# A change to a kernel

A Trainium2 kernel in raw Bass. Each change is traced through the code before it is run; then its result is given, and at the end why.

## The inputs

From the reference program:

~~~python
kernel_name = 'mk_perceiver_d2_seqx_r2_98d705'
~~~

The reference program's inputs, by name, type and shape:

~~~text
x: float32 [4, 128, 512]
ctx_1024: float32 [4, 2048, 512]
mask_1x1xSxS2_bk0: bool [1, 1, 128, 2048]
L0_xattn_Wq: float32 [512, 512]
L0_xattn_bq: float32 [512]
L0_xattn_Wk: float32 [512, 512]
L0_xattn_bk: float32 [512]
L0_xattn_Wv: float32 [512, 512]
L0_xattn_bv: float32 [512]
L0_xattn_Wo: float32 [512, 512]
L0_xattn_bo: float32 [512]
L0_attn_w_attn: float32 [512, 2056]
L0_attn_w_proj: float32 [1024, 512]
L0_attn_ln_w: float32 [64]
L0_ffn_rw1: float32 [512, 2048]
L0_ffn_rb1: float32 [2048]
L0_ffn_rw2: float32 [2048, 8]
L0_ffn_rb2: float32 [8]
L0_ffn_w1: float32 [8, 512, 2048]
L0_ffn_b1: float32 [8, 2048]
L0_ffn_w2: float32 [8, 2048, 512]
L0_ffn_b2: float32 [8, 512]
L1_xattn_Wq: float32 [512, 512]
L1_xattn_bq: float32 [512]
L1_xattn_Wk: float32 [512, 512]
L1_xattn_bk: float32 [512]
L1_xattn_Wv: float32 [512, 512]
L1_xattn_bv: float32 [512]
L1_xattn_Wo: float32 [512, 512]
L1_xattn_bo: float32 [512]
L1_xattn_gamma: float32 [512]
L1_xattn_beta: float32 [512]
L1_attn_ln_w: float32 [512]
L1_attn_ln_b: float32 [512]
L1_attn_tmk: float32 [512]
L1_attn_tmv: float32 [512]
L1_attn_tmr: float32 [512]
L1_attn_decay_w: float32 [512]
L1_attn_Wk: float32 [512, 512]
L1_attn_Wv: float32 [512, 512]
L1_attn_Wr: float32 [512, 512]
L1_attn_Wo: float32 [512, 512]
L1_ffn_router_w: float32 [512, 8]
L1_ffn_router_b: float32 [8]
L1_ffn_we_gate: float32 [8, 512, 512]
L1_ffn_we_up: float32 [8, 512, 512]
L1_ffn_we_down: float32 [8, 512, 512]
~~~

## The kernel

This version passes the check below. Parts that the changes do not touch are left out, as marked.

~~~python
from contextlib import ExitStack
import numpy as np
import concourse.bass as bass
from concourse import mybir
from concourse.alu_op_type import AluOpType as ALU
ACT = mybir.ActivationFunctionType
AX = mybir.AxisListType
F32 = mybir.dt.float32
F32R = mybir.dt.float32r
U8 = mybir.dt.uint8
U32 = mybir.dt.uint32
P = 128
D = 512
C = D // P
NB = 4
TOK = NB * P
KEYS = 2048
HEADS = 16
HD = D // HEADS
# ... lines 20 to 22 left out
QH, KVH, RD = 16, 8, 64
# ... lines 24 to 27 left out
class Mem:
# ... lines 29 to 32 left out
    def sb(self, name, shape, dt=F32):
        return self.ctx.enter_context(self.nc.sbuf_tensor(f"{self.stage}_{name}", shape, dt))
# ... lines 35 to 41 left out
class Steps:
    def __init__(self, engine, sem, turn=0, per_turn=0):
        self.engine, self.sem, self.base, self.n = engine, sem, turn * per_turn, 0
    def then(self, ins):
        self.mark(ins)
        self.engine.wait_ge(self.sem, self.base + self.n)
# ... lines 48 to 50 left out
    def wait(self):
        self.engine.wait_ge(self.sem, self.base + self.n)
def f32(ap):
    return ap.bitcast(F32)
# ... lines 55 to 58 left out
def keep_busy(pe, k, bank, n):
    for _ in range(2 * n):
        pe.matmul(bank[:, 0:2 * P], k["warm"][:, 0:P], k["warm"][:], start=True, stop=True)
# ... lines 62 to 67 left out
def measure_rows(nc, s, k, x, b, twice=False):
    s.then(nc.vector.bn_stats(k["stats"][:, b, :], x[:, b, :]))
    s.then(nc.vector.bn_aggr(k["mv"][:, b, :], k["stats"][:, b, :]))
    s.mark(nc.vector.tensor_scalar_add(k["ve"][:, 0, b:b + 1], k["mv"][:, b, 1:2], LN_EPS))
    if twice:
        s.mark(nc.vector.tensor_scalar(k["ve"][:, 1, b:b + 1], k["mv"][:, b, 1:2], 1.0 + LN_EPS, LN_EPS * LN_EPS, ALU.mult, ALU.add))
# ... lines 74 to 87 left out
def stage_constants(nc, k):
    with ExitStack() as ctx:
        m = Mem(nc, ctx, "const", k["spent"])
        filled, cut = m.sem("filled"), m.sem("cut")
# ... lines 92 to 109 left out
def after(engine, sem, n):
    if n > 0:
        engine.wait_ge(sem, n)
def stage_cross(nc, k, name, t, L, x, x_in, mask, norm, prefetch):
# ... lines 114 to 121 left out
    LAG = 2
# ... lines 123 to 127 left out
    with ExitStack() as ctx:
        m = Mem(nc, ctx, name, k["spent"])
        wk_hi, wk_lo = (m.sb(n, [P, C * D], F32R) for n in ("wk_hi", "wk_lo"))
        wv_hi, wv_lo = (tile[:, 0, :] for tile in k["home"])
# ... lines 132 to 140 left out
        part, acc = m.sb("part", [P, 2, D]), m.sb("acc", [P, 2, D])
# ... lines 142 to 169 left out
        step, gap_done, wt_done, wn_done, scaled, joined = (sem(s) for s in ("step", "gap_done", "wt_done", "wn_done", "scaled", "joined"))
        a_turned, aT_done, out_made, out_read = (sem(s) for s in ("a_turned", "aT_done", "out_made", "out_read"))
        done, acc_scaled, early_scaled, early_joined, late_joined = (sem(s) for s in ("done", "acc_scaled", "early_scaled", "early_joined", "late_joined"))
        ps = k["ps"]
        S, TB, OB, KV = ps[0:4], ps[4:6], ps[6], ps[7]
        QB = (S[2], OB, TB[1], TB[0])
        YB = (KV, KV, KV, S[3])
# ... lines 177 to 188 left out
        with nc.Block() as block:
# ... lines 190 to 227 left out
            def _(pool):
# ... lines 229 to 233 left out
                def join(g):
# ... lines 235 to 242 left out
                    for j, rows in enumerate((acc[:, b % 2, :], part[:, i % 2, :])):
                        heads = rows.rearrange("p (h d) -> p h d", h=HEADS)
# ... lines 245 to 278 left out
            def _(pe):
# ... lines 280 to 294 left out
                def project_v(g, n):
# ... lines 296 to 302 left out
                    to = TB[at] if at < LAG else KV
# ... lines 304 to 323 left out
                def scores(u):
# ... lines 325 to 330 left out
                    for i, (q_part, k_part) in enumerate(((qhi, khi), (qhi, klo), (qlo, khi))):
                        for h in range(HPT):
                            rows = slice(h * HD, (h + 1) * HD)
# ... lines 334 to 454 left out
            def _(dve):
# ... lines 456 to 491 left out
                def keep_q(c):
# ... lines 493 to 501 left out
                    nc.vector.tensor_tensor(qlo[:, c, :], qf[:, c, :], f32(qhi[:, c, :]), ALU.subtract).then_inc(q_done, 1)
# ... lines 503 to 507 left out
                def max_of(u, h):
# ... lines 509 to 518 left out
                    else:
                        nc.vector.tensor_reduce(into, S[h][:], AX.X, ALU.max, negate=True).then_inc(max_done, 1)
# ... lines 521 to 524 left out
                def keep_output(u):
# ... lines 526 to 532 left out
                    to = acc[:, b % 2, :] if i == 0 else part[:, i % 2, :]
                    dve.wait_ge(o_turned, u + 1)
                    nc.vector.tensor_copy(to[:, o * P:(o + 1) * P], OB[:, P:2 * P]).then_inc(oc_done, 1)
                def join_block(u):
# ... lines 537 to 540 left out
                    nc.vector.tensor_tensor(new.rearrange("p (h d) -> p h d", h=HPT), OB[:, P:2 * P].rearrange("p (h d) -> p h d", h=HPT),
                                            wn[:, 1, o * HPT:(o + 1) * HPT].unsqueeze(2).to_broadcast([P, HPT, HD]), ALU.mult).then_inc(oc_done, 1)
# ... lines 543 to 545 left out
                def fold_max(g):
                    b, i = g // NCH, g % NCH
                    dve.wait_ge(max_done, HPT * C * (g + 1))
                    s.wait()
# ... lines 550 to 553 left out
                    nc.vector.tensor_tensor(gap[:, 0, :], new, old, ALU.subtract).then_inc(gap_done, 1)
                    nc.vector.tensor_tensor(gap[:, 1, :], new, here, ALU.subtract).then_inc(gap_done, 1)
# ... lines 556 to 568 left out
                def finish(b):
                    dve.wait_ge(x_ready, NB)
                    dve.wait_ge(out_made, b + 1)
                    if norm:
                        nc.vector.tensor_tensor(y[b], YB[b][:], bo_row[:], ALU.add).then_inc(out_read, 1)
                    else:
                        nc.vector.tensor_tensor(x[:, b, :], x[:, b, :], YB[b][:], ALU.add).then_inc(out_read, 1)
# ... lines 576 to 651 left out
                if norm:
                    measure_out(2)
                    s.wait()
# ... lines 655 to 657 left out
                    s.wait()
# ... lines 659 to 667 left out
            def _(act):
                def split_wk():
# ... lines 670 to 673 left out
                    nc.scalar.copy(wk_hi[:], wk_raw).then_inc(wk_split, 1)
                def split_first(at):
# ... lines 676 to 678 left out
                    nc.scalar.copy(wv_hi[:, of], wv_raw[:, of]).then_inc(wv_split, FIRST)
                    for c in range(at, at + FIRST):
                        nc.scalar.copy(chi[0][:, c, :], raw[:, c, :]).then_inc(chi_done, 1)
                def high_part(g, c):
# ... lines 683 to 690 left out
                    nc.scalar.copy(chi[g % 2][:, c, :], raw[:, c, :]).then_inc(chi_done, 1)
                def deviations():
                    if x_in is not None:
                        act.wait_ge(var_done, 1)
                    nc.scalar.sqrt(std[:], row_ve).then_inc(std_done, 1)
                def keep_xT():
                    for c in (0, 1):
                        act.wait_ge(x_turned, c + 1)
                        nc.scalar.copy(xT[:, c, :], S[c][:]).then_inc(xT_done, 1)
                def high_k(g, o):
                    act.wait_ge(k_made, C * g + o + 1)
                    nc.scalar.activation(khi[:, g % 2, o, :], KV[:], ACT.Identity, bias=bk_col[:, o:o + 1]).then_inc(khi_done, 1)
                def keep_v(g, n):
# ... lines 704 to 713 left out
                    nc.scalar.copy(v[:, at % VR, :], (TB[at] if at < LAG else KV)[:]).then_inc(v_done, 1)
                def exponent(u, h):
# ... lines 716 to 721 left out
                    nc.scalar.activation(pr[:, u % 2, h, :], S[h][:], ACT.Exp, bias=nmax[:, b % 2, i, at:at + 1],
                                         scale=-1.0 if masked else 1.0,
                                         accum_out=den[:, b % 2, i, at:at + 1]).then_inc(exp_done, 1)
                def keep_turned(u, n):
                    act.wait_ge(p_turned, T4 * u + n + 1)
                    after(act, pv_made, u)
                    nc.scalar.copy(pt[:, n, :], TB[1][:]).then_inc(pt_act, 1)
                def keep_output(u):
                    act.wait_ge(pv_made, u + 1)
                    nc.scalar.copy(oT[:, u % 2, :], OB[:, 0:P]).then_inc(oT_done, 1)
# ... lines 732 to 737 left out
                def keep_a(b, half):
                    act.wait_ge(a_turned, 2 * b + half + 1)
                    after(act, out_made, b)
                    for c in (0, 1):
                        at = 2 * half + c
                        src = TB[half][:, c * P:(c + 1) * P] if b == NB - 1 else OB[:, (2 + c) * P:(3 + c) * P]
                        nc.scalar.activation(aT[:, at, :], src, ACT.Identity, bias=bv_col[:, at:at + 1]).then_inc(aT_done, 1)
# ... lines 745 to 749 left out
                deviations()
# ... lines 751 to 801 left out
def stage_retention(nc, k, t, x, x_out, slots, prefetch):
    QD, KD = QH * RD, KVH * RD
    WIDE = QD + 2 * KD + KVH
    ROT = QH + KVH
    NPJ = WIDE // D + 1
    with ExitStack() as ctx:
# ... lines 808 to 810 left out
        wp = m.sb("wp", [P, 2 * C, D])
        rot = m.sb("rot", [P, 2, RD])
        lnw = m.sb("lnw", [P, 1])
        causal = m.sb("causal", [P, P])
        upto = m.sb("upto", [P, P])
        later = m.sb("later", [P, P])
# ... lines 817 to 819 left out
        qkr = m.sb("qkr", [P, ROT, RD])
        qks = m.sb("qks", [P, ROT, RD])
        qr = m.sb("qr", [P, QH, RD])
# ... lines 823 to 829 stand in the diff
        um, ru = m.sb("um", [P, QH]), m.sb("ru", [P, QH])
# ... lines 831 to 837 stand in the diff
        S = {}
# ... lines 839 to 852 stand in the diff
                for g in (4, 2, 3):
                    n = min(D, WIDE - g * D)
                    sp.dma_start(w[:, :, (g - 2) * D:(g - 2) * D + n], t["L0_attn_w_attn"][:, :, g * D:g * D + n]).then_inc(w_in[g], 16)
                sp.dma_start(rot[:], t["rotary"]).then_inc(S["const_in"], 16)
                for i in range(P // RD):
                    sp.dma_start(lnw[i * RD:(i + 1) * RD, :], t["L0_attn_ln_w"].rearrange("(d o) -> d o", o=1),
                                 allow_slow_non_contiguous=True).then_inc(S["lnw_in"], 16)
                sp.dma_start(wp[:], t["L0_attn_w_proj"]).then_inc(S["wp_in"], 16)
                sp.wait_ge(S["zero"], 1)
                sp.dma_start(slots.rearrange("(i p) d -> p i d", p=P), zero[:].to_broadcast([P, slots.shape[0] // P, D])) \
# ... lines 863 to 869 stand in the diff
                        sp.wait_ge(S["res"], b + 1)
                        sp.dma_start(x_out[b], x[:, b, :]).then_inc(S["stored"], 16)
                    sp.wait_ge(S["stored"], 16 * NB)
            @block.gpsimd
            def _(pool):
                clear_spent(nc, k["spent"])
                nc.gpsimd.memset(vx[:, :, :, RD:RD + 1], 1.0).then_inc(S["filled"], 1)
                nc.gpsimd.memset(zero[:], 0.0).then_inc(S["zero"], 1)
                nc.gpsimd.affine_select(out=causal[:], in_=k["ones"][:], compare_op=ALU.is_ge, fill=0.0, base=0,
                                        pattern=[[-1, P]], channel_multiplier=1).then_inc(S["filled"], 1)
                nc.gpsimd.affine_select(out=upto[:], in_=k["ones"][:], compare_op=ALU.is_ge, fill=0.0, base=0,
                                        pattern=[[1, P]], channel_multiplier=-1).then_inc(S["filled"], 1)
                nc.gpsimd.affine_select(out=later[:], in_=k["ones"][:], compare_op=ALU.is_gt, fill=0.0, base=0,
                                        pattern=[[-1, P]], channel_multiplier=1).then_inc(S["filled"], 1)
            @block.tensor
            def _(pe):
                def turn_x(b):
                    pe.wait_ge(S["xn"], b + 1)
                    for c in range(C):
                        last = pe.transpose(ps[b][:, c * P:(c + 1) * P], xn[:, b, c * P:(c + 1) * P], k["ident"][:])
# ... lines 890 to 896 stand in the diff
                        elif b == 0:
                            pe.wait_ge(w_in[g], 16)
                        else:
# ... lines 900 to 903 left out
                        if at >= 2:
                            pe.wait_ge(S["proj_read"], b * NPJ + at - 1)
                        for c in range(C):
                            last = pe.matmul(ps[5 + at % 2][:, 0:n], xT[:, b, c, :], early[g][:, c, :] if g < 2 else w[:, c, (g - 2) * D:(g - 2) * D + n],
# ... lines 908 to 914 stand in the diff
                            pe.wait_ge(S["rotated"], 3 * b + 2)
                        if i == 1:
                            pe.wait_ge(S["proj_read"], (b + 1) * NPJ)
                        if i == 2:
                            pe.wait_ge(S["rotated"], 3 * b + 3)
                            pe.wait_ge(S["qk_copied"], 3 * b + 1)
                        for j in range(4):
                            at = ((i % 2) * 4 + j) * P
# ... lines 923 to 934 stand in the diff
                    pe.wait_ge(S["xT"], NB)
                    for r in range(2):
                        for h in range(KVH):
# ... lines 938 to 940 left out
                def multiply_values(b, i):
                    pe.wait_ge(S["a_copied"], 4 * b + i + 1)
                    for h in range(4 * i, 4 * i + 4):
                        last = pe.matmul(ps[i][:, (h % 4) * (RD + 1):(h % 4 + 1) * (RD + 1)], aT[:, h, :],
                                         vx[:, b, h // 2, :], start=True, stop=True)
# ... lines 946 to 951 stand in the diff
                        if i >= 2:
                            pe.wait_ge(S["a_copied"], 4 * b + i - 1)
                        for j in range(4):
                            last = pe.transpose(ps[4 + i % 2][:, j * P:(j + 1) * P], s_abs[:, i * 4 + j, :], k["ident"][:])
                        last.then_inc(S["a_turned"], 1)
                        if b == NB - 1 and i > 0:
# ... lines 958 to 983 stand in the diff
                    turn_x(b)
                turn_qk(0)
                sum_decay(0)
                for b in range(NB):
                    scores(b)
                    if b + 1 < NB:
# ... lines 990 to 1003 stand in the diff
                def keep_xT(b):
# ... lines 1005 to 1011 stand in the diff
                    src = ps[5 + at % 2]
                    if g < 3:
                        ins = nc.scalar.copy(qk[:, g * 8:(g + 1) * 8, :], src[:].rearrange("p (h d) -> p h d", d=RD))
                    elif g == 3:
                        ins = nc.scalar.copy(vx[:, b, :, 0:RD], src[:].rearrange("p (h d) -> p h d", d=RD))
# ... lines 1017 to 1025 stand in the diff
                    for i in range(3):
                        act.wait_ge(S["qk_turned"], 3 * b + i + 1)
                        dst = (qT if i < 2 else kT)[:, (i % 2) * 4:(i % 2 + 1) * 4, :].rearrange("p h t -> p (h t)")
                        nc.scalar.copy(dst, ps[4 + i % 2][:]).then_inc(S["qk_copied"], 1)
                def decays(b):
                    for i in range(2):
                        act.wait_ge(S["decay_made"], 2 * b + i + 1)
                        nc.scalar.activation(decay[:, i * 4:(i + 1) * 4, :].rearrange("p h s -> p (h s)"), ps[6 + i][:],
                                             ACT.Exp, scale=0.5).then_inc(S["decay_exp"], 1)
                def magnitudes(b):
                    for r in range(2):
                        act.wait_ge(S["scores"], 2 * b + r + 1)
                        nc.scalar.activation(s_abs[:, r * KVH:(r + 1) * KVH, :], ps2[r][:].rearrange("p (h s) -> p h s", s=P), ACT.Abs,
                                             scale=float(RD) ** -0.5).then_inc(S["abs"], 1)
# ... lines 1040 to 1042 left out
                def keep_a_part(b, i):
                    act.wait_ge(S["a_turned"], 4 * b + i + 1)
                    nc.scalar.copy(aT[:, i * 4:(i + 1) * 4, :].rearrange("p h t -> p (h t)"), ps[4 + i % 2][:]).then_inc(S["a_copied"], 1)
# ... lines 1046 to 1048 left out
                def last_squares():
                    for i in range(4):
                        if i % 2 == 0:
                            act.wait_ge(S["r_ready"], NB + i // 2)
                        for h in range(4 * i, 4 * i + 4):
                            last = nc.scalar.activation(s_abs[:, h, :], u[:, h, :], ACT.Square, scale=ru[:, h:h + 1])
                        last.then_inc(S["squared"], 1)
                        if i > 0:
                            keep_a_part(NB - 1, i - 1)
                    keep_a_part(NB - 1, 3)
                def weigh_output(half):
# ... lines 1060 to 1072 stand in the diff
                early, final = slice(0, NB - 1), slice(NB - 1, NB)
                nc.scalar.sqrt(std[:, early], ve[:, early]).then_inc(S["std"], 1)
# ... lines 1075 to 1084 stand in the diff
                decays(0)
                for b in range(NB):
                    more = b + 1 < NB
# ... lines 1088 to 1098 stand in the diff
                        deviations(b - 1, 0, QH)
# ... lines 1100 to 1109 stand in the diff
                        keep_qk(b + 1)
# ... lines 1111 to 1119 stand in the diff
                s = Steps(dve, S["lstep"])
                def normalise(b):
                    nc.vector.tensor_scalar(xn[:, b, :], x[:, b, :], mv[:, b, 0:1], rstd[:, b:b + 1],
                                            ALU.subtract, ALU.mult).then_inc(S["xn"], 1)
                def turn_pairs(heads):
                    n = heads.stop - heads.start
                    pairs = qk[:, heads].rearrange("p h (i e) -> p h i e", e=2)
                    spairs = qks[:, heads].rearrange("p h (i e) -> p h i e", e=2)
                    sinp = rot[:, 1, :].rearrange("p (i e) -> p i e", e=2)
                    s.mark(nc.vector.tensor_tensor(qkr[:, heads], qk[:, heads], rot[:, 0:1, :].to_broadcast([P, n, RD]), ALU.mult))
                    for e in range(2):
                        sin_e = sinp[:, :, e].unsqueeze(1).to_broadcast([P, n, RD // 2])
                        s.mark(nc.vector.tensor_tensor(spairs[:, :, :, e], pairs[:, :, :, 1 - e], sin_e, ALU.mult))
                def open_gate():
# ... lines 1134 to 1146 stand in the diff
                    dve.wait_ge(S["proj_read"], 3)
                    turn_pairs(slice(0, QH))
                    dve.wait_ge(S["e_gate"], 1)
                    nc.vector.tensor_scalar_add(gate[:, 3, :], gate[:, 2, :], 1.0).then_inc(S["gate_1"], 1)
                    s.wait()
                    for r in range(2):
                        mine = slice(r * KVH, (r + 1) * KVH)
                        nc.vector.tensor_tensor(qr[:, r:QH:2, :], qkr[:, mine], qks[:, mine], ALU.add).then_inc(S["rotated"], 1)
                    cut_decay(0)
                    dve.wait_ge(S["proj_read"], 4)
                    turn_pairs(slice(QH, ROT))
                    s.wait()
# ... lines 1159 to 1188 stand in the diff
                    for r in range(2):
                        dve.wait_ge(S["abs"], 2 * b + r + 1)
                        for e in range(2):
                            heads, mine = slice(r * KVH + e, (r + 1) * KVH, 2), slice(r * KVH // 2, (r + 1) * KVH // 2)
                            s.mark(nc.vector.scalar_tensor_tensor(out=u[:, heads, :], in0=s_abs[:, heads, :], scalar=1e-30,
                                                                  in1=decay[:, mine, :], op0=ALU.add, op1=ALU.mult))
                        if b == NB - 1:
                            half = slice(r * KVH, (r + 1) * KVH)
                            s.wait()
                            s.then(nc.vector.tensor_reduce(um[:, half], u[:, half, :], AX.X, ALU.max))
                            nc.vector.reciprocal(ru[:, half], um[:, half]).then_inc(S["r_ready"], 1)
                    if b < NB - 1:
# ... lines 1201 to 1209 stand in the diff
                    for i, four, num in groups:
                        dve.wait_ge(S["num"], 4 * b + i + 1)
                        s.mark(nc.vector.reduce_sum(col[:, 0, four], num[:, :, 0:RD], AX.X))
                        s.mark(nc.vector.tensor_scalar_add(col[:, 1, four], num[:, :, RD], 1e-6))
                    s.wait()
                    s.mark(nc.vector.tensor_scalar(col[:, 2, heads], col[:, 0, heads], 1.0 / RD, None, ALU.mult))
                    s.then(nc.vector.scalar_tensor_tensor(out=col[:, 3, heads], in0=col[:, 1, heads], scalar=1e-9, in1=col[:, 1, heads],
                                                          op0=ALU.mult, op1=ALU.mult))
# ... lines 1218 to 1232 stand in the diff
                def add_output(b):
                    dve.wait_ge(S["out_made"], b + 1)
                    nc.vector.tensor_tensor(x[:, b, :], x[:, b, :], YB[b][:], ALU.add).then_inc(S["res"], 1)
# ... lines 1236 to 1241 left out
                nc.vector.tensor_scalar_add(ve[:, NB - 1:NB], mv[:, NB - 1, 1:2], LN_EPS).then_inc(S["final"], 1)
# ... lines 1243 to 1246 left out
                dve.wait_ge(S["filled"], 4)
                normalise(NB - 1)
                dve.wait_ge(S["const_in"], 16)
                rotate_first()
                for b in range(NB):
# ... lines 1252 to 1271 stand in the diff
def stage_experts(nc, k, name, t, x, x_out, xg, od, layer, prefetch, second):
    HT = HID // P if layer == 0 else C
    GR = HT // C
# ... lines 1275 to 1298 left out
    place = {block: n for n, block in enumerate(stream)}
    ps_of = k["ps"]
    with ExitStack() as ctx:
# ... lines 1302 to 1312 left out
        whi = [k["home"][0]] + [m.sb(f"whi{i + 1}", [P, n, C * D], F32R) for i, n in enumerate(sizes)]
        wlo = [k["home"][1]] + [m.sb(f"wlo{i + 1}", [P, n, C * D], F32R) for i, n in enumerate(sizes)]
# ... lines 1315 to 1345 left out
        part = ob[:, 0, :]
# ... lines 1347 to 1364 left out
        before = m.sb("before", [P, P])
# ... lines 1366 to 1373 left out
        s_ = {n: m.sem(n) for n in ("rw_in", "b_in", "wide", "folds", "xThi", "here", "late_made", "probs", "late_turned", "late_kept", "dstep", "std", "xn", "turned", "xT", "h_made", "h_read", "logits_made",
                                    "logits_kept", "logits", "gap", "e2", "filled", "cut", "taken", "seen", "ranked", "slots", "owners", "scattered",
                                    "we", "we_turned", "weT", "y_made", "y_added", "b1_more", "out", "stored", "summed", "squared", "low_slots", "late_apart", "low_prob", "late_near", "xn_hi", "xn_lo", "xT_late")}
# ... lines 1377 to 1382 left out
        hhi_done, hlo_done, out_made, out_kept = (m.sem(n) for n in ("hhi", "hlo", "out_made", "out_kept"))
# ... lines 1384 to 1387 left out
        ps = k["ps"]
        HB, TB, OB, XB = ps[0:2], ps[2:4], ps[4:6], ps[6]
# ... lines 1390 to 1393 left out
        with nc.Block() as block:
            @block.sync
            def _(sp):
# ... lines 1397 to 1457 left out
                if x_out is not None:
                    for b in range(NB):
                        sp.wait_ge(s_["out"], b + 1)
                        sp.dma_start(x_out[b], x[:, b, :]).then_inc(s_["stored"], 16)
                    sp.wait_ge(s_["stored"], 16 * NB)
            @block.gpsimd
            def _(pool):
                clear_spent(nc, k["spent"])
                nc.gpsimd.memset(rw2_wide, 0.0).then_inc(s_["filled"], 1)
                nc.gpsimd.memset(seen[:, 0, :], 0.0).then_inc(s_["cut"], 1)
                nc.gpsimd.affine_select(out=before[:], in_=k["ones"][:], compare_op=ALU.is_gt, fill=0.0, base=0,
                                        pattern=[[1, P]], channel_multiplier=-1).then_inc(s_["cut"], 1)
                for to, pattern, base in ((number[:], [[1, NE]], 0), (first_slot[:], [[P, NE]], 0),
# ... lines 1471 to 1473 left out
                    nc.gpsimd.iota(to, pattern=pattern, base=base, channel_multiplier=0,
                                   allow_small_or_imprecise_dtypes=True).then_inc(s_["cut"], 1)
                pool.wait_ge(s_["filled"], 1)
# ... lines 1477 to 1480 left out
                for b in range(NB):
                    pool.wait_ge(s_["xn_hi"], b + 1)
                    nc.gpsimd.tensor_tensor(xn_lo[:, b, :], xn[:, b, :], f32(xn_hi[:, b, :]), ALU.subtract).then_inc(s_["xn_lo"], 1)
# ... lines 1484 to 1495 left out
            def _(pe):
# ... lines 1497 to 1545 left out
                pe.wait_ge(s_["cut"], 9)
# ... lines 1547 to 1629 left out
                def turn_h(g):
# ... lines 1631 to 1635 left out
                    to = TB[g % 2] if first else TB[0]
# ... lines 1637 to 1917 left out
                nc.vector.tensor_reduce(fold[:], k["ident"][:].rearrange("p (g e) -> p e g", g=C)[:, 0:NE, :], AX.X, ALU.add) \
# ... lines 1919 to 2019 left out
                        nc.vector.tensor_tensor(k["home"][1][:, n, :], k["land"][i][:], f32(k["home"][0][:, n, :]), ALU.subtract) \
# ... lines 2021 to 2115 left out
def stage_rwkv(nc, k, t, x, x_out, prefetch):
    KINDS = 3
    with ExitStack() as ctx:
# ... lines 2119 to 2143 left out
        ps = k["ps"]
        with nc.Block() as block:
# ... lines 2146 to 2168 left out
            def _(pe):
                def flat(tile, c):
# ... lines 2171 to 2211 left out
            def _(act):
# ... lines 2213 to 2243 left out
                for b in range(NB):
                    nc.scalar.activation(z[:, b, :], x[:, b, :], ACT.Identity, bias=shift[:, b:b + 1],
                                         scale=grow[:, b:b + 1]).then_inc(s_["xz"], 1)
# ... lines 2247 to 2256 left out
            def _(dve):
                s = Steps(dve, s_["dstep"])
                def low_weights(i):
                    dve.wait_ge(s_["whi"], i + 1)
                    nc.vector.tensor_tensor(wlo[i][:], raw[i % 2], f32(whi[i][:]), ALU.subtract).then_inc(s_["wlo"], 1)
# ... lines 2262 to 2316 left out
def build(nc, t, out, stages=99):
# ... lines 2318 to 2321 left out
    with ExitStack() as ctx:
        k = {
            "ident": ctx.enter_context(nc.sbuf_tensor("ident", [P, P], F32)),
            "ones": ctx.enter_context(nc.sbuf_tensor("ones", [P, P], F32)),
            "warm": ctx.enter_context(nc.sbuf_tensor("warm", [P, 2 * P], F32R)),
            "stats": ctx.enter_context(nc.sbuf_tensor("row_stats", [P, NB, 6], F32)),
            "mv": ctx.enter_context(nc.sbuf_tensor("row_mv", [P, NB, 2], F32)),
            "ve": ctx.enter_context(nc.sbuf_tensor("row_ve", [P, 2, NB], F32)),
            "low_mean": ctx.enter_context(nc.sbuf_tensor("low_mean", [P, NB], F32)),
            "row_var": ctx.enter_context(nc.sbuf_tensor("row_var", [P, NB], F32)),
            "home": [ctx.enter_context(nc.sbuf_tensor(n, [P, 2, C * D], F32R)) for n in ("home_hi", "home_lo")],
            "land": [ctx.enter_context(nc.sbuf_tensor(f"land{i}", [P, C * D], F32)) for i in range(2)],
# ... lines 2334 to 2337 left out
            "root": ctx.enter_context(nc.sbuf_tensor("root", [P, 1], F32)),
# ... lines 2339 to 2344 left out
        rows = ctx.enter_context(nc.sbuf_tensor("rows", [P, NB, D], F32))
# ... lines 2346 to 2416 left out
~~~

## The check

Each version is built for the chip and then run in the instruction-level simulator with its race detector on. The run must end, and the outputs must be finite and agree with the reference within bounds. A version can fail by a data race, a semaphore race, a deadlock, NaN or inf, wrong values, a read of memory that it has not written, or a refusal by the build. The simulator fills memory that was never written with NaN and refuses most reads of bytes that still belong to an earlier tile.

## Change 1, to the kernel above

~~~diff
--- before.py
+++ after.py
@@ -823,7 +823,8 @@
         kr = m.sb("kr", [P, KVH, RD])
         vx = m.sb("vx", [P, NB, KVH, RD + 1])
         gate = m.sb("gate", [P, 6, KVH])
-        cut = m.sb("cut", [P, KVH, P])
+        cut_hi, cut_lo = m.sb("cut_hi", [P, KVH, P], F32R), m.sb("cut_lo", [P, KVH, P], F32R)
+        upto_r, step_hi, step_lo = m.sb("upto_r", [P, P], F32R), m.sb("step_hi", [P, KVH], F32R), m.sb("step_lo", [P, KVH])
         decay = m.sb("decay", [P, KVH, P])
         qT, kT = m.sb("qT", [P, KVH, P]), m.sb("kT", [P, KVH // 2, P])
         s_abs, u = m.sb("s_abs", [P, QH, P]), m.sb("u", [P, QH, P])
@@ -831,7 +832,8 @@
         aT = m.sb("aT", [P, QH, P])
         y, yc = m.sb("y", [P, QH, RD]), m.sb("yc", [P, QH, RD])
         col = m.sb("col", [P, 6, QH])
-        yT = m.sb("yT", [P, 2 * C, P])
+        yThi, yTlo = m.sb("yThi", [P, 2 * C, P], F32R), m.sb("yTlo", [P, 2 * C, P], F32R)
+        wphi, wplo = (tile[:].rearrange("p i (c d) -> p (i c) d", d=D) for tile in k["home"])
         mv, ve = k["mv"], k["ve"][:, 0, :]
         std, rstd = m.sb("std", [P, NB]), m.sb("rstd", [P, NB])
         zero = m.sb("zero", [P, 1, D])
@@ -839,14 +841,13 @@
         for n in ("zero", "zeroed", "const_in", "wp_in", "filled", "lstep", "fstep", "bstep", "std", "xn", "xturned", "xT", "proj", "proj_read",
                   "gate_in", "e_gate", "gate_1", "l_gate", "cut", "decay_made", "decay_exp", "rotated", "qk_turned", "qk_copied",
                   "scores", "abs", "r_ready", "squared", "a_turned", "a_copied", "num", "num_read", "yvar", "ystd", "y_ready",
-                  "y_turned", "y_copied", "lnw_in", "wp_done", "sums", "final", "out_made", "res", "stored"):
+                  "y_turned", "y_copied", "y_high", "y_low", "lnw_in", "wp_done", "wp_low", "upto_r", "sums", "final", "out_made", "res", "stored"):
             S[n] = m.sem(n)
         w_in = [m.sem(f"w_in{g}") for g in range(NPJ)]
         ps, ps2 = k["ps"], k["ps2"]
         landings = list(k["landings"])
         YB = [ps[6], ps[6], ps[6], ps[7]]
-        def order(b):
-            return (0, 4, 1, 2, 3) if b == 0 else (0, 1, 2, 3, 4)
+        ORDER = (0, 4, 1, 2, 3)
         with nc.Block() as block:
             @block.sync
             def _(sp):
@@ -863,7 +864,7 @@
                     .then_inc(S["zeroed"], 16)
                 sp.wait_ge(S["zeroed"], 16)
                 for i, src in enumerate(prefetch):
-                    sp.wait_ge(S["proj"], (NB - 1) * NPJ + i + 1)
+                    sp.wait_ge(S["proj"], (NB - 1) * NPJ + ORDER.index(i) + 1)
                     land_next(sp, k, i, src)
                 if x_out is not None:
                     for b in range(NB):
@@ -890,7 +891,7 @@
                     last.then_inc(S["xturned"], 1)
                 def project(b):
                     pe.wait_ge(S["xT"], b + 1)
-                    for at, g in enumerate(order(b)):
+                    for at, g in enumerate(ORDER):
                         n = min(D, WIDE - g * D)
                         if b == 0 and g < 2:
                             pe.wait_ge(k["landed"][g], 16 * landings[g])
@@ -908,7 +909,7 @@
                                              start=(c == 0), stop=(c == C - 1))
                         last.then_inc(S["proj"], 1)
                 def turn_qk(b):
-                    after(pe, S["y_copied"], 2 * (b - 1))
+                    after(pe, S["y_low"], 2 * (b - 1))
                     for i in range(3):
                         flat = (qr if i < 2 else kr)[:].rearrange("p h d -> p (h d)")
                         if i == 0:
@@ -923,12 +924,15 @@
                             last = pe.transpose(ps[4 + i % 2][:, j * P:(j + 1) * P], flat[:, at:at + P], k["ident"][:])
                         last.then_inc(S["qk_turned"], 1)
                 def sum_decay(b):
-                    pe.wait_ge(S["cut"], b + 1)
-                    pe.wait_ge(S["filled"], 4)
+                    pe.wait_ge(S["upto_r"], 1)
                     after(pe, S["res"], b - 1)
-                    for i in range(2):
-                        pe.matmul(ps[6 + i][:], upto[:], cut[:, i * 4:(i + 1) * 4, :].rearrange("p h s -> p (h s)"),
-                                  start=True, stop=True).then_inc(S["decay_made"], 1)
+                    for n, part in enumerate((cut_hi, cut_lo)):
+                        pe.wait_ge(S["cut"], 2 * b + n + 1)
+                        for i in range(2):
+                            last = pe.matmul(ps[6 + i][:], upto_r[:], part[:, i * 4:(i + 1) * 4, :].rearrange("p h s -> p (h s)"),
+                                             start=(n == 0), stop=(n == 1))
+                            if n == 1:
+                                last.then_inc(S["decay_made"], 1)
                 def scores(b):
                     pe.wait_ge(S["qk_copied"], 3 * b + 3)
                     after(pe, S["num_read"], 4 * b)
@@ -946,6 +950,8 @@
                     last.then_inc(S["num"], 1)
                 def numerators(b):
                     for i in range(4):
+                        if b == NB - 1 and i > 0:
+                            keep_busy(pe, k, ps[7], 2)
                         pe.wait_ge(S["squared"], 4 * b + (i + 1 if b == NB - 1 else 4))
                         if i == 1 and b + 1 < NB:
                             pe.wait_ge(S["proj_read"], (b + 2) * NPJ)
@@ -958,26 +964,43 @@
                             multiply_values(b, i - 1)
                     for i in range(3 if b == NB - 1 else 0, 4):
                         multiply_values(b, i)
+                def turn_y(b, i):
+                    flat = y[:].rearrange("p h d -> p (h d)")
+                    pe.wait_ge(S["y_ready"], 2 * b + i + 1)
+                    for j in range(4):
+                        last = pe.transpose(ps[4 + i][:, j * P:(j + 1) * P], flat[:, (i * 4 + j) * P:(i * 4 + j + 1) * P], k["ident"][:])
+                    last.then_inc(S["y_turned"], 1)
+                def multiply_high(b, i):
+                    pe.wait_ge(S["wp_low"], 2)
+                    pe.wait_ge(S["y_copied"], 2 * b + i + 1)
+                    for c in range(4 * i, 4 * i + 4):
+                        pe.matmul(YB[b][:], yThi[:, c, :], wphi[:, c, :], start=(c == 0), stop=False)
+                        last = pe.matmul(YB[b][:], yThi[:, c, :], wplo[:, c, :], start=False, stop=False)
+                    if i == 1:
+                        last.then_inc(S["y_high"], 1)
+                def multiply_low(b, i):
+                    pe.wait_ge(S["y_low"], 2 * b + i + 1)
+                    for c in range(4 * i, 4 * i + 4):
+                        last = pe.matmul(YB[b][:], yTlo[:, c, :], wphi[:, c, :], start=False, stop=(c == 2 * C - 1))
+                    if i == 1:
+                        last.then_inc(S["out_made"], 1)
                 def output(b):
-                    flat = y[:].rearrange("p h d -> p (h d)")
-                    def turn_y(i):
-                        pe.wait_ge(S["y_ready"], 2 * b + i + 1)
-                        for j in range(4):
-                            last = pe.transpose(ps[4 + i][:, j * P:(j + 1) * P], flat[:, (i * 4 + j) * P:(i * 4 + j + 1) * P], k["ident"][:])
-                        last.then_inc(S["y_turned"], 1)
-                    def multiply(i):
-                        pe.wait_ge(S["wp_done"], 2 * C)
-                        pe.wait_ge(S["y_copied"], 2 * b + i + 1)
-                        for c in range(4 * i, 4 * i + 4):
-                            last = pe.matmul(YB[b][:], yT[:, c, :], wp[:, c, :], start=(c == 0), stop=(c == 2 * C - 1))
-                        return last
-                    turn_y(0)
-                    if b < NB - 1:
-                        turn_y(1)
-                    multiply(0)
-                    if b == NB - 1:
-                        turn_y(1)
-                    multiply(1).then_inc(S["out_made"], 1)
+                    turn_y(b, 0)
+                    turn_y(b, 1)
+                    multiply_high(b, 0)
+                    multiply_high(b, 1)
+                    if b == NB - 2:
+                        pe.wait_ge(S["y_low"], 2 * b + 1)
+                        turn_y(NB - 1, 0)
+                    multiply_low(b, 0)
+                    multiply_low(b, 1)
+                def last_output():
+                    b = NB - 1
+                    multiply_high(b, 0)
+                    turn_y(b, 1)
+                    multiply_low(b, 0)
+                    multiply_high(b, 1)
+                    multiply_low(b, 1)
                 turn_x(0)
                 project(0)
                 for b in range(1, NB):
@@ -990,14 +1013,14 @@
                         project(b + 1)
                     else:
                         pe.wait_ge(S["decay_exp"], 2 * NB)
-                        keep_busy(pe, k, ps[7], 13)
+                        keep_busy(pe, k, ps[7], 15)
                     numerators(b)
                     if b > 0:
                         output(b - 1)
                     if b + 1 < NB:
                         turn_qk(b + 1)
                         sum_decay(b + 1)
-                output(NB - 1)
+                last_output()
                 keep_busy(pe, k, ps[4], 8)
             @block.scalar
             def _(act):
@@ -1005,7 +1028,7 @@
                     act.wait_ge(S["xturned"], b + 1)
                     nc.scalar.copy(xT[:, b].rearrange("p c t -> p (c t)"), ps[b][:]).then_inc(S["xT"], 1)
                 def keep_projection(b, g):
-                    at = order(b).index(g)
+                    at = ORDER.index(g)
                     act.wait_ge(S["proj"], b * NPJ + at + 1)
                     if g == 0:
                         after(act, S["rotated"], 3 * b)
@@ -1017,9 +1040,10 @@
                     else:
                         ins = nc.scalar.copy(gate[:, 0, :], src[:, 0:KVH])
                     ins.then_inc(S["proj_read"], 1)
-                def gates(b):
+                def gate_exp(b):
                     act.wait_ge(S["gate_in"], b + 1)
                     nc.scalar.activation(gate[:, 2, :], gate[:, 1, :], ACT.Exp, scale=-1.0).then_inc(S["e_gate"], 1)
+                def gate_log(b):
                     act.wait_ge(S["gate_1"], b + 1)
                     nc.scalar.activation(gate[:, 4, :], gate[:, 3, :], ACT.Ln).then_inc(S["l_gate"], 1)
                 def keep_qk(b):
@@ -1060,13 +1084,15 @@
                     act.wait_ge(S["wp_in"], 16)
                     act.wait_ge(S["lnw_in"], 16 * (P // RD))
                     for c in range(half * C, (half + 1) * C):
-                        nc.scalar.activation(wp[:, c, :], wp[:, c, :], ACT.Identity, scale=lnw[:, 0:1]).then_inc(S["wp_done"], 1)
+                        nc.scalar.activation(wphi[:, c, :], wp[:, c, :], ACT.Identity, scale=lnw[:, 0:1]).then_inc(S["wp_done"], 1)
                 def deviations(b, at, n):
                     act.wait_ge(S["yvar"], b + 1 + (1 if at else 0))
                     nc.scalar.sqrt(col[:, 1, at:at + n], col[:, 2, at:at + n]).then_inc(S["ystd"], 1)
                 def keep_y_half(b, i):
                     act.wait_ge(S["y_turned"], 2 * b + i + 1)
-                    nc.scalar.copy(yT[:, i * 4:(i + 1) * 4, :].rearrange("p c t -> p (c t)"), ps[4 + i][:]).then_inc(S["y_copied"], 1)
+                    after(act, S["y_high"], b)
+                    after(act, S["y_low"], 2 * b)
+                    nc.scalar.copy(yThi[:, i * 4:(i + 1) * 4, :].rearrange("p c t -> p (c t)"), ps[4 + i][:]).then_inc(S["y_copied"], 1)
                 def keep_y(b):
                     for i in range(2):
                         keep_y_half(b, i)
@@ -1075,10 +1101,11 @@
                 keep_xT(0)
                 act.wait_ge(S["final"], 1)
                 nc.scalar.sqrt(std[:, final], ve[:, final]).then_inc(S["std"], 1)
-                for g in order(0):
+                for g in ORDER:
                     keep_projection(0, g)
                     if g == 1:
-                        gates(0)
+                        gate_exp(0)
+                        gate_log(0)
                 for b in range(1, NB):
                     keep_xT(b)
                 keep_qk(0)
@@ -1088,11 +1115,14 @@
                     magnitudes(b)
                     if more:
                         keep_projection(b + 1, 0)
+                        keep_projection(b + 1, 4)
                         if b == 0:
                             weigh_output(0)
+                        gate_exp(b + 1)
                         keep_projection(b + 1, 1)
                         if b == 0:
                             weigh_output(1)
+                        gate_log(b + 1)
                         keep_projection(b + 1, 2)
                         squares(b)
                     else:
@@ -1100,10 +1130,7 @@
                         last_squares()
                     if more:
                         keep_projection(b + 1, 3)
-                        keep_projection(b + 1, 4)
                         keep_a(b)
-                    if more:
-                        gates(b + 1)
                     if 0 < b < NB - 1:
                         keep_y(b - 1)
                     if more:
@@ -1111,9 +1138,9 @@
                         decays(b + 1)
                     if b + 2 < NB:
                         deviations(b, 0, QH)
+                deviations(NB - 1, 0, KVH)
                 keep_y(NB - 2)
-                for i in range(2):
-                    deviations(NB - 1, i * KVH, KVH)
+                deviations(NB - 1, KVH, KVH)
                 keep_y(NB - 1)
             @block.vector
             def _(dve):
@@ -1134,13 +1161,29 @@
                     s.then(nc.vector.tensor_scalar_add(gate[:, 0, :], gate[:, 0, :], 6.906768))
                     nc.vector.scalar_tensor_tensor(out=gate[:, 1, :], in0=gate[:, 0, :], scalar=-1.0, in1=gate[:, 0, :],
                                                    op0=ALU.mult, op1=ALU.max).then_inc(S["gate_in"], 1)
+                def cut_parts(b):
+                    s.then(nc.vector.tensor_copy(step_hi[:], gate[:, 5, :]))
+                    s.then(nc.vector.tensor_tensor(step_lo[:], gate[:, 5, :], f32(step_hi[:]), ALU.subtract))
+                    for to, step in ((cut_hi, f32(step_hi[:])), (cut_lo, step_lo[:])):
+                        nc.vector.tensor_tensor(to[:], later[:].unsqueeze(1).to_broadcast([P, KVH, P]),
+                                                step.unsqueeze(2).to_broadcast([P, KVH, P]), ALU.mult).then_inc(S["cut"], 1)
+                def low_weights(half):
+                    rows = slice(half * C, (half + 1) * C)
+                    dve.wait_ge(S["wp_done"], (half + 1) * C)
+                    nc.vector.scalar_tensor_tensor(out=wplo[:, rows, :], in0=wp[:, rows, :], scalar=lnw[:, 0:1], in1=f32(wphi[:, rows, :]),
+                                                   op0=ALU.mult, op1=ALU.subtract).then_inc(S["wp_low"], 1)
+                def low_y(b, i):
+                    dve.wait_ge(S["y_copied"], 2 * b + i + 1)
+                    after(dve, S["out_made"], b)
+                    nc.vector.tensor_tensor(yTlo[:, i * 4:(i + 1) * 4, :].rearrange("p c t -> p (c t)"), ps[4 + i][:],
+                                            f32(yThi[:, i * 4:(i + 1) * 4, :]).rearrange("p c t -> p (c t)"), ALU.subtract).then_inc(S["y_low"], 1)
                 def cut_decay(b):
                     dve.wait_ge(S["l_gate"], b + 1)
                     s.then(nc.vector.scalar_tensor_tensor(out=gate[:, 5, :], in0=gate[:, 0, :], scalar=0.0, in1=gate[:, 4, :],
                                                           op0=ALU.min, op1=ALU.subtract))
                     dve.wait_ge(S["filled"], 4)
-                    nc.vector.tensor_tensor(cut[:], later[:].unsqueeze(1).to_broadcast([P, KVH, P]),
-                                            gate[:, 5, :].unsqueeze(2).to_broadcast([P, KVH, P]), ALU.mult).then_inc(S["cut"], 1)
+                    nc.vector.tensor_copy(upto_r[:], upto[:]).then_inc(S["upto_r"], 1)
+                    cut_parts(0)
                 def rotate_first():
                     dve.wait_ge(S["proj_read"], 2)
                     open_gate()
@@ -1159,30 +1202,26 @@
                     halves = [tile[:, QH:ROT].rearrange("p (r j) d -> p r j d", r=2) for tile in (qkr, qks)]
                     nc.vector.tensor_tensor(kr[:].rearrange("p (j r) d -> p r j d", r=2), halves[0], halves[1], ALU.add).then_inc(S["rotated"], 1)
                 def rotate(b):
-                    dve.wait_ge(S["proj_read"], b * NPJ + 2)
+                    dve.wait_ge(S["e_gate"], b + 1)
+                    nc.vector.tensor_scalar_add(gate[:, 3, :], gate[:, 2, :], 1.0).then_inc(S["gate_1"], 1)
+                    dve.wait_ge(S["proj_read"], b * NPJ + 3)
                     turn_pairs(slice(0, QH))
                     s.wait()
                     after(dve, S["qk_turned"], 3 * b)
                     for r in range(2):
                         mine = slice(r * KVH, (r + 1) * KVH)
                         nc.vector.tensor_tensor(qr[:, r:QH:2, :], qkr[:, mine], qks[:, mine], ALU.add).then_inc(S["rotated"], 1)
-                    dve.wait_ge(S["proj_read"], b * NPJ + NPJ)
-                    s.then(nc.vector.tensor_scalar_add(gate[:, 0, :], gate[:, 0, :], 6.906768))
-                    nc.vector.scalar_tensor_tensor(out=gate[:, 1, :], in0=gate[:, 0, :], scalar=-1.0, in1=gate[:, 0, :],
-                                                   op0=ALU.mult, op1=ALU.max).then_inc(S["gate_in"], 1)
+                    dve.wait_ge(S["proj_read"], b * NPJ + 4)
                     turn_pairs(slice(QH, ROT))
                     s.wait()
                     halves = [tile[:, QH:ROT].rearrange("p (r j) d -> p r j d", r=2) for tile in (qkr, qks)]
                     nc.vector.tensor_tensor(kr[:].rearrange("p (j r) d -> p r j d", r=2), halves[0], halves[1], ALU.add).then_inc(S["rotated"], 1)
-                    dve.wait_ge(S["e_gate"], b + 1)
-                    nc.vector.tensor_scalar_add(gate[:, 3, :], gate[:, 2, :], 1.0).then_inc(S["gate_1"], 1)
-                    s.wait()
+                def cut_next(b):
                     dve.wait_ge(S["l_gate"], b + 1)
                     s.then(nc.vector.scalar_tensor_tensor(out=gate[:, 5, :], in0=gate[:, 0, :], scalar=0.0, in1=gate[:, 4, :],
                                                           op0=ALU.min, op1=ALU.subtract))
                     after(dve, S["decay_made"], 2 * b)
-                    nc.vector.tensor_tensor(cut[:], later[:].unsqueeze(1).to_broadcast([P, KVH, P]),
-                                            gate[:, 5, :].unsqueeze(2).to_broadcast([P, KVH, P]), ALU.mult).then_inc(S["cut"], 1)
+                    cut_parts(b)
                 def weigh(b):
                     dve.wait_ge(S["decay_exp"], 2 * b + 2)
                     s.then(nc.vector.tensor_tensor(decay[:], decay[:], causal[:].unsqueeze(1).to_broadcast([P, KVH, P]), ALU.mult))
@@ -1201,9 +1240,11 @@
                         s.wait()
                         s.then(nc.vector.tensor_reduce(um[:], u[:], AX.X, ALU.max))
                         s.then(nc.vector.reciprocal(ru[:], um[:]))
+                        dve.wait_ge(S["proj_read"], (b + 1) * NPJ + 2)
+                        open_gate()
                         nc.vector.tensor_tensor(u[:], u[:], ru[:].unsqueeze(2).to_broadcast([P, QH, P]), ALU.mult) \
                             .then_inc(S["r_ready"], 1)
-                def standardise(b, at, n):
+                def centre(b, at, n):
                     heads = slice(at, at + n)
                     groups = [(i, slice(i * 4, (i + 1) * 4), ps[i][:, 0:4 * (RD + 1)].rearrange("p (h d) -> p h d", h=4))
                               for i in range(at // 4, (at + n) // 4)]
@@ -1218,15 +1259,21 @@
                     for i, four, num in groups:
                         nc.vector.tensor_tensor(yc[:, four, :], num[:, :, 0:RD],
                                                 col[:, 2, four].unsqueeze(2).to_broadcast([P, 4, RD]), ALU.subtract).then_inc(S["num_read"], 1)
+                def spread(b, at, n):
+                    heads = slice(at, at + n)
                     dve.wait_ge(S["num_read"], 4 * b + (at + n) // 4)
-                    after(dve, S["y_turned"], 2 * b)
-                    s.then(nc.vector.tensor_tensor(y[:, heads, :], yc[:, heads, :], yc[:, heads, :], ALU.mult))
-                    s.then(nc.vector.reduce_sum(col[:, 4, heads], y[:, heads, :], AX.X))
+                    to = qks if b == NB - 1 else y
+                    if b < NB - 1:
+                        after(dve, S["y_turned"], 2 * b)
+                    s.then(nc.vector.tensor_tensor(to[:, heads, :], yc[:, heads, :], yc[:, heads, :], ALU.mult))
+                    s.then(nc.vector.reduce_sum(col[:, 4, heads], to[:, heads, :], AX.X))
                     nc.vector.scalar_tensor_tensor(out=col[:, 2, heads], in0=col[:, 4, heads], scalar=1.0 / RD, in1=col[:, 3, heads],
                                                    op0=ALU.mult, op1=ALU.add).then_inc(S["yvar"], 1)
                 def scale(b, at, n):
                     heads = slice(at, at + n)
                     dve.wait_ge(S["ystd"], b + 1 + (1 if at else 0))
+                    if b == NB - 1:
+                        dve.wait_ge(S["y_turned"], 2 * b - 1 + (1 if at else 0))
                     s.then(nc.vector.reciprocal(col[:, 5, heads], col[:, 1, heads]))
                     nc.vector.tensor_tensor(y[:, heads, :], yc[:, heads, :], col[:, 5, heads].unsqueeze(2).to_broadcast([P, n, RD]), ALU.mult) \
                         .then_inc(S["y_ready"], 2 * n // QH)
@@ -1252,20 +1299,35 @@
                     weigh(b)
                     if b + 1 < NB:
                         rotate(b + 1)
-                    if b + 1 < NB:
-                        standardise(b, 0, QH)
+                        cut_next(b + 1)
+                        centre(b, 0, QH)
                         if b > 0:
+                            for i in range(2):
+                                low_y(b - 1, i)
                             add_output(b - 1)
+                        spread(b, 0, QH)
+                        if b == 0:
+                            low_weights(0)
+                            low_weights(1)
                         if b + 2 < NB:
                             scale(b, 0, QH)
                 scale(NB - 2, 0, QH)
+                dve.wait_ge(S["res"], NB - 2)
+                for b in range(NB - 2):
+                    measure_rows(nc, s, k, x, b)
+                centre(NB - 1, 0, KVH)
+                spread(NB - 1, 0, KVH)
+                centre(NB - 1, KVH, KVH)
                 for i in range(2):
-                    standardise(NB - 1, i * KVH, KVH)
-                    scale(NB - 1, i * KVH, KVH)
+                    low_y(NB - 2, i)
+                scale(NB - 1, 0, KVH)
+                spread(NB - 1, KVH, KVH)
+                scale(NB - 1, KVH, KVH)
+                low_y(NB - 1, 0)
                 add_output(NB - 2)
                 dve.wait_ge(S["res"], NB - 1)
-                for b in range(NB - 1):
-                    measure_rows(nc, s, k, x, b)
+                measure_rows(nc, s, k, x, NB - 2)
+                low_y(NB - 1, 1)
                 add_output(NB - 1)
                 dve.wait_ge(S["res"], NB)
                 measure_rows(nc, s, k, x, NB - 1)
~~~

### Trace

1. Hunks in order.
- `cut` becomes `cut_hi`, `cut_lo` (F32R); new `upto_r`, `step_hi`, `step_lo`; `yT` becomes `yThi`, `yTlo`; `wphi`, `wplo` are views of `k["home"]`.
- New semaphores `y_high`, `y_low`, `wp_low`, `upto_r`. `ORDER = (0, 4, 1, 2, 3)` serves every block, and the prefetch wait follows it.
- `turn_qk` waits on `y_low`. `sum_decay` is two passes over ps[6], ps[7]. `keep_busy` on ps[7] enters `numerators(3)`.
- `output` is split into high and low products, and `last_output` is new.
- ACT: `gates` splits, g=4 is read second, weights go to `wphi`, `keep_y_half` gains waits, and the last deviations move.
- DVE: `cut_parts`, `low_weights`, `low_y`, `cut_next`; `open_gate` moves into `weigh`; `standardise` splits into `centre` and `spread`; the tail is reordered.

2. Shapes and space. `home` is [P, 2, 2048], and `"p i (c d) -> p (i c) d"` with d=512 gives [P, 8, 512], which is 2*C rows. Growth is 4 KiB for cut, 4 KiB for yT and about 0.6 KiB of small tiles. The printed retention tiles, with xT, xn and w taken at natural sizes, come to about 137 KiB, and the shared ones to about 58 KiB. That is near 196 of the roughly 208 KiB the Trainium skill (SBUF) gives. Some allocations are left out, `qk` (6 KiB) among them, but a margin near 6 KiB remains.

3. Is `home` live during this stage? `early[g]` is waited for through `k["landed"][g]`, so it is a landing tile. Prefetch 0 waits proj 15+0+1=16 and prefetch 1 waits 15+2+1=18, which are exactly the g=0 and g=1 products of block 3. Nothing printed here reads `home` other than as wphi and wplo.

4. Weights. ACT writes wphi[c] with eight `wp_done` increments. `low_weights(0)` waits 4 and `low_weights(1)` waits 8. Each computes wp*lnw - wphi, since `wp` is no longer scaled in place. `multiply_high` waits `wp_low` 2. DVE issues both in trip 0 before `scale(0)`; ACT runs both `weigh_output` calls before `squares(0)`, so no cycle forms.

5. Decay. For b=0: gate 5, then `filled` 4, then upto_r, step_hi (`s.then`), step_lo (`s.then`), then cut 1 and 2. PE waits `upto_r` 1, cut 2b+1, then 2b+2. Each bank has start at n=0 and stop at n=1; two open groups in different banks do not clear one another's bits. `cut_next(b)` waits decay_made 2b, which is incremented only by the n=1 products, so both cut tiles are finished with. The masks are 0/1, so hi+lo keeps the value. Both matmul operands are F32R.

6. Does ACT overwrite gate[0] too early with `keep_projection(b+1, 4)`? `decays(b)` precedes it on ACT and waits decay_made 2b+2, which needs cut 2b+2, which follows the DVE read of gate 0 and gate 4. That holds for b=0, 1 and 2. The later writes hold too: gate 1 is rewritten after e_gate, gate 3 after l_gate, and gate 2 after gate_1.

7. Gate cycle, b=0: ACT reads g=0 and g=4 (proj_read 7) and waits gate_in 2. DVE in `weigh(0)` waits proj_read 5+2=7, opens the gate, then signals r_ready. `rotate(1)` waits e_gate 2, gives gate_1 2, waits proj_read 8 (g=1) and then 9 (g=2). ACT does g=1, `gate_log`, g=2, `squares`. Everything advances; b=2 is the same with 17, 18, 19.

8. Projection banks: at=1 writes ps[6], where ACT reads the decay. The wait for that may stand in left-out lines 900 to 903. If it is keyed by `at` the reorder is harmless; if by g==1 it would come too late. The printed lines do not settle this; the bank test beside them, `if at >= 2`, is keyed by `at`.

9. y path, b=0: `turn_y` fills ps[4], ps[5]; ACT copies to yThi (y_copied 1, 2); DVE `low_y` waits the copy before reading the same bank, so ACT and DVE never meet there. `turn_qk(2)` waits y_low 2 before refilling ps[4]. For b=1, ACT waits y_high 1 and y_low 2; DVE waits out_made 1 before yTlo is rewritten. Blocks 0 and 1 match in trips 1 and 2.
DVE in trip 1 reaches `low_y(0)` after `centre(1)`, which needs num 8; PE produces that in `numerators(1)` before `output(0)`. Good order. `sum_decay(b+1)` still waits res b before reusing ps[6].

10. Tail. DVE: `scale(2)` gives y_ready 6; `centre(3,0)`; `spread(3,0)` gives yvar 4; `centre(3,8)` needs num 16, from `numerators(3)`; `low_y(2,0)` and `low_y(2,1)` wait y_copied 5 and 6. ACT does `deviations(3,0)` on yvar 4, then `keep_y(2)`. PE does turn_y(2,0), turn_y(2,1) and the high products, waits y_low 5, then enters turn_y(3,0), which waits y_ready 7. DVE `scale(3,0)` waits ystd 4 and y_turned 2*3-1=5, both reachable, and gives 7. PE finishes the low products with y_low 5 and 6: out_made 3.

11. Second half: `spread(3,8)` gives yvar 5, ACT gives ystd 5, and `scale(3,8)` waits y_turned 6 and gives y_ready 8. ACT copies on y_turned 7, y_high 3, y_low 6. `low_y(3,0)` waits y_copied 7 and out_made 3. PE: high 0, turn_y(3,1) into ps[5] (y_low 6 already waited), low 0 on y_low 7. `add_output(2)` needs out_made 3 only. `low_y(3,1)` waits y_copied 8. No cycle, and ps[7] starts once at c=0 and stops at c=7 in the low pass.

12. Is y[0:8] overwritten while block 2 is being transposed? y_turned 5 is turn_y(2,0), the one that reads flat 0:512. The squares for block 3 go to `qks`, last read in `rotate(3)` and followed by abs waits that descend from `rotated`. Its 24 heads cover 16.

13. col aliasing: `centre(3,8)` touches heads 8 to 15 while ACT works on 0 to 7. `spread(3,0)` waits num_read 14 and `spread(3,8)` waits 16; both counts match two increments per half. For b<3, `spread` waits y_turned 2b before using y as scratch.

14. `keep_busy` on ps[7] in `numerators(3)` follows decay_exp 8, so ACT is done there and the real group has not begun. The final `keep_busy` on ps[4] follows y_low 7. `measure_rows` for blocks 0 and 1 waits res 2, and block 2 waits res 3.

15. Weighing. No certain fault appears. The riskiest new access is turn_y(3,0) writing ps[4] inside `output(2)`; `pe.wait_ge(S["y_low"], 2 * b + 1)` closes it. The residue is the left-out wait in `project` and the unprinted space. The forecast is a pass.

Verdict before the run: it passes the check (chance of passing: 83 in 100).

### Result

The version passed the check. It also gave the right result on a Trainium2 chip.

## Why change 1 passed

A near version failed with a data race:

~~~text
RaceCondition: Single-core race (core 0)
WRITE(land1) without proper synchronization with prior op READ(land1) which is PE instruction #4810, but this WRITE is only synchronized with PE instructions through #4809. The current op is SDMA packets on HWDGE queue of SP (qSPDynamicHW) engines 0,1,2,3,4,5,6,7,8,9,10,11,12,13,14,15 (#39 on engine 0).
Prior Instruction I-9401 :  PE Matmult wait:S[ret_proj_read]>=16 out=[dt.float32@bank_set+512:[[2048, 128], [1, 512]]] in=[dt.float32@land1_set:[[2048, 128], [1, 512]], dt.float32@ret_xT_set+1536:[[2048, 128], [1, 128]]] start_tensor_calc=True stop_tensor_calc=False tile_size=(128, 128) tile_position=(0, 0) 
[cut]
~~~

From that version to this one:

~~~diff
--- before.py
+++ after.py
@@ -865,5 +865,5 @@
                 sp.wait_ge(S["zeroed"], 16)
                 for i, src in enumerate(prefetch):
-                    sp.wait_ge(S["proj"], (NB - 1) * NPJ + i + 1)
+                    sp.wait_ge(S["proj"], (NB - 1) * NPJ + ORDER.index(i) + 1)
                     land_next(sp, k, i, src)
                 if x_out is not None:
~~~

The change makes block 3 project in `ORDER = (0, 4, 1, 2, 3)`, while `land_next` refills the landing tiles that hold the weights for g=0 and g=1. Five `proj` increments per block put the g=0 product at 16, g=4 at 17 and g=1 at 18. The line `sp.wait_ge(S["proj"], (NB - 1) * NPJ + ORDER.index(i) + 1)` therefore waits 16 for tile 0 and 18 for tile 1.

The near version kept `i + 1`, so tile 1 was released at 17, after g=4 and before g=1. The message fits: the matmul reads `land1`, waits `ret_proj_read>=16`, which is `b * NPJ + at - 1` with b=3 and at=2, and has `start_tensor_calc=True`. It is the first of the g=1 product. The write was ordered only through PE #4809, one instruction earlier.

Before the change, `order(b)` gave (0, 1, 2, 3, 4) for block 3, so the old count matched.

The rule that decides comes from the code and the message: a refill must be ordered after the last reader, here by a wait on the count that this reader increments. PE matmuls complete in program order, as the Trainium skill (TensorE) states, so 18 covers all four g=1 matmuls. The chip result was right for this version; the near version on a chip is not run.

The trace in hindsight. The forecast was right. Step 3 decided it: it recounted 16 and 18 and tied them to the g=0 and g=1 products of block 3, the second of which the near version broke. It inferred from `k["landed"][g]` that `early[g]` is a landing tile; the message's `land1` confirms this. Step 8 left open the wait for ps[6] in the omitted lines of `project`, and step 2 left unprinted allocations; the clean build and run settle both for this version.

To carry over. When the order of a loop that reads prefetched buffers changes, recompute each refill's semaphore count from the new position of that buffer's last reader, not from the buffer's index.
